# A change to a kernel

A Trainium2 kernel in raw Bass. Each change is traced through the code before it is run; then its result is given, and at the end why.

## The inputs

The reference program's inputs, by name, type and shape:

~~~text
L0_attn_x: float32 [4, 1024, 256]
L0_attn_w_q: float32 [256, 256]
L0_attn_w_k: float32 [256, 64]
L0_attn_w_v: float32 [256, 64]
L0_attn_w_o: float32 [256, 256]
L0_attn_attn_norm_w: float32 [256]
L0_attn_moe_norm_w: float32 [256]
L0_attn_gate_w: float32 [256, 8]
L0_attn_w1: float32 [8, 256, 128]
L0_attn_w3: float32 [8, 256, 128]
L0_attn_w2: float32 [8, 128, 256]
L0_ffn_gate_w: float32 [704, 256]
L0_ffn_up_w: float32 [704, 256]
L0_ffn_down_w: float32 [256, 704]
L0_ffn_gate_s: float32 [704]
L0_ffn_up_s: float32 [704]
L0_ffn_down_s: float32 [256]
~~~

## The kernel

This version passes the check below. Parts that the changes do not touch are left out, as marked.

~~~python
from contextlib import ExitStack
import numpy as np
import concourse.bass as bass
from concourse import mybir
P = 128
F32 = mybir.dt.float32
F32R = mybir.dt.float32r
BF16 = mybir.dt.bfloat16
ALU = mybir.AluOpType
ACT = mybir.ActivationFunctionType
AX_X = mybir.AxisListType.X
B, L, D = 4, 1024, 256
NH, NKV, HD = 16, 4, 16
NE, INTER = 8, 128
FI = 704
EPS = 1e-5
SCALE = HD ** -0.5
ROPE_BASE = 10000.0
TILES = L // P
CH = 512
CHUNKS = L // CH
CT = CH // P
KD = D // P
FM = -(-FI // P)
FIP = FM * P
GH = NH // NKV
QK = (NH + NKV) * HD
QKV = QK + NKV * HD
NEG = -1e30
TERMS = [(0, 0), (0, 1), (1, 0), (1, 1), (0, 2), (2, 0)]
SROWS = len(TERMS) * HD
MROWS = 3
QH = NH // 2
VW = 32
def smax_units(c):
    units = []
    for qt in range(c * CT, (c + 1) * CT):
        for k0 in range(0, (qt + 1) * P, CH):
            kn = min(CH, (qt + 1) * P - k0)
            n = min(GH, CH // kn)
            units += [(qt, list(range(j, j + n)), k0, kn) for j in range(0, GH, n)]
    return units
GROUPS = [(g, c) for c in range(CHUNKS) for g in range(NKV)]
def turn_of(g, c):
    return c * NKV + g
def attention_plan():
    todo, due = [], []
    for g, c in GROUPS:
        for u in range(len(smax_units(c))):
            todo.append(("max", g, c, u))
            due = [(n - 1, s) for n, s in due]
            todo += [s for n, s in due if n == 0]
            due = [(n, s) for n, s in due if n]
        due.append((MROW_BEHIND, ("mrow", g, c)))
    last_row = due[-1][1]
    plan, todo = todo[:LEAD], todo[LEAD:]
    steps = [(g, c, kt) for g, c in GROUPS for kt in range((c + 1) * CT)]
    cost = [(300 + CH - max(0, kt - c * CT) * P) if (g, c, kt) <= LAST_MAX or c == 0 or g < LAST_MAX[0] else 0
            for g, c, kt in steps]
    total, spent = sum(cost), 0
    for (g, c, kt), w in zip(steps, cost):
        before = GROUPS[turn_of(g, c) - 1] if (g, c) != (0, 0) else None
        plan.append(("score", g, c, kt))
        if kt:
            plan.append(("value", g, c, kt - 1))
        elif before:
            plan.append(("value", *before, (before[1] + 1) * CT - 1))
        if kt == 2 and before:
            plan.append(("turn", *before))
        plan += BESIDE_SCORES.get((g, c, kt), [])
        plan += todo[len(todo) * spent // total:len(todo) * (spent + w) // total]
        spent += w
        if (g, c, kt) == LAST_ROW:
            plan.append(last_row)
    plan.append(("value", NKV - 1, CHUNKS - 1, CHUNKS * CT - 1))
    plan.append(("turn", NKV - 1, CHUNKS - 1))
    return plan
LEAD = 41
MROW_BEHIND = 4
LAST_MAX = (NKV - 2, 1, 4)
LAST_ROW = (NKV - 2, 1, 5)
SLOTS = 5
NORM_JOBS = 4
BESIDE_SCORES = {
    (0, 1, 3): [("ao", 0, 0)], (0, 1, 4): [("ao_lo", 0, 0)], (0, 1, 5): [("ao", 0, 1)], (0, 1, 6): [("ao_lo", 0, 1)],
    (0, 1, 7): [("wo", 0, 0), ("resx", 0, 0)],
    (1, 1, 0): [("res", 0, 0)], (1, 1, 1): [("stt", 0, 0)], (1, 1, 3): [("wo", 0, 1), ("resx", 0, 1)],
    (1, 1, 4): [("res", 0, 1)], (1, 1, 5): [("stt", 0, 1)], (1, 1, 6): [("r2", 0)], (1, 1, 7): [("hm", 0, 0)],
    (2, 1, 0): [("hm", 0, 1)], (2, 1, 3): [("hmt", 0, 0)], (2, 1, 4): [("hmt_lo", 0, 0)], (2, 1, 5): [("hmt", 0, 1)],
    (2, 1, 6): [("hmt_lo", 0, 1)], (2, 1, 7): [("lg", 0)],
    (3, 1, 3): [("lt", 0), ("route", 0, 0)], (3, 1, 4): [("route", 0, 1)], (3, 1, 5): [("e", 0), ("route", 0, 2)],
    (3, 1, 6): [("route", 0, 3)], (3, 1, 7): [("ct", 0), ("ct_out", 0)],
}
BESIDE_EXPERTS = {
# ... lines 95 to 105 left out
EARLY_FROM, EARLY = 6, 6
def early_steps(plan, j):
    lead = [s for s in plan if s[0] != "score"][:next(n for n, s in enumerate(plan) if s[0] == "score")]
    part = lead[EARLY * (j - EARLY_FROM):EARLY * (j - EARLY_FROM + 1)] if j >= EARLY_FROM else []
    return part[:2], part[2:]
def micro_steps(steps):
    main, side, out = [], [], []
    for s in steps:
        if s[0] == "score":
            main += [s + (0,), s + (1,)]
        elif s[0] == "value":
            main.append(s)
        else:
            side.append(s)
    for n, s in enumerate(main):
        out += [s] + side[len(side) * n // len(main):len(side) * (n + 1) // len(main)]
    return out if main else side
def segments(plan):
    cuts = [n for n, s in enumerate(plan) if s[0] == "score"] + [len(plan)]
    return [plan[:cuts[0]]] + [plan[a:b] for a, b in zip(cuts, cuts[1:])]
class Count:
    def __init__(self, sem, per, base=0):
        self.sem, self.per, self.base = sem, per, base
    def at(self, b, k):
        return b * self.per + (k + self.base)
def build(nc, x, w_q, w_k, w_v, w_o, attn_w, moe_w, gate_w, w1, w3, w2,
          fg_w, fu_w, fd_w, fg_s, fu_s, fd_s, cos2, sin2, out):
    plan = attention_plan()
    units = [smax_units(c) for c in range(CHUNKS)]
    order = {}
    for step in plan:
        order[step] = sum(1 for s in order if s[0] == step[0])
    N_MAX, N_STEP = sum(1 for s in plan if s[0] == "max"), sum(1 for s in plan if s[0] == "score")
    N_HALF = NKV * CHUNKS
    spare = {s: n for n, s in enumerate(s for s in plan if s[0] in ("max", "mrow", "turn"))}
    N_SPARE = len(spare)
# ... lines 142 to 144 left out
    def bank_of(s):
        return 1 if s == last_turn else spare[s] % 2
    ctx = ExitStack()
    with ctx:
        def sb(name, shape, dt):
            return ctx.enter_context(nc.sbuf_tensor(name, shape, dt))
        def sem(name):
            return ctx.enter_context(nc.semaphore(name))
        def count(name, per, base=0):
            return Count(sem(name), per, base)
        def pair(name, shape):
            return [sb(name + "_hi", shape, F32R), sb(name + "_lo", shape, F32R)]
# ... lines 157 to 189 left out
        gsil = sb("gsil", [P, TILES, D], F32)
        vt = sb("vt", [P, TILES, NKV, VW], F32)
        mxa = sb("mxa", [P, 2, GH, TILES], F32)
        mxb = sb("mxb", [P, 2, GH, CT], F32)
# ... lines 194 to 204 left out
        def shared(*stages):
            made, sizes = [], []
            for stage in stages:
                with ExitStack() as here:
                    got, size = [], 0
                    for name, shape, dt in stage:
                        got.append(here.enter_context(nc.sbuf_tensor(name, shape, dt)))
                        size += int(np.prod(shape[1:])) * (2 if dt == BF16 else 4)
                made.append(got)
                sizes.append(size)
            ctx.enter_context(nc.sbuf_tensor("hold_" + stages[0][0][0], [P, max(sizes)], mybir.dt.uint8))
            return made
        ((stage_w,), (qs, ks), (aoT_hi, aoT_lo, hm, x1, lgT, sgm)) = shared(
            [("stage_w", [P, SLOTS, 2048], F32)],
            [("qs", [P, CHUNKS, NH, CH], BF16), ("ks", [P, NKV, L], BF16)],
            [("aoT_hi", [P, KD, CH], F32R), ("aoT_lo", [P, KD, CH], F32R),
             ("hm", [P, CT, D], F32), ("x1", [P, TILES, D], F32), ("lgT", [NE, CHUNKS, CH], F32), ("sgm", [P, 2, CH], F32)])
        ((pexp,), (xn, sgf, hd_hi, hd_lo), (_, gu_hi, gu_lo)) = shared(
            [("pexp", [P, 4, 2, CH], F32)],
            [("xn", [P, CT, D], F32), ("sgf", [P, 2, CH], F32),
             ("hd_hi", [P, 2, CH], F32R), ("hd_lo", [P, 2, CH], F32R)],
            [("below_gu", [P, CT, D], F32), ("gu_hi", [P, 3, CH], F32R), ("gu_lo", [P, 3, CH], F32R)])
        ((qkT,), (hmT_hi, hmT_lo)) = shared(
            [("qkT", [P, 9, L], BF16)],
            [("hmT_hi", [P, KD, L], F32R), ("hmT_lo", [P, KD, L], F32R)])
        ((ao, ot), (qk, ra, rb, rr)) = shared(
            [("ao", [P, TILES, D], F32), ("ot", [P, 2, CH], F32)],
            [("qk", [P, 4, QK], F32), ("ra", [P, 2, QK], F32), ("rb", [P, 2, QK], F32),
             ("rr", [P, 2, 3, P], F32)])
        low_row = sgf[0:1, 0, 0:P]
        gsT = gsil[:, :, :].rearrange("p t d -> p (t d)").rearrange("p (k l) -> p k l", k=KD)
        aoT, gu, hd, hmT = [aoT_hi, aoT_lo], [gu_hi, gu_lo], [hd_hi, hd_lo], [hmT_hi, hmT_lo]
        ps_spare = ctx.enter_context(nc.psum_tensor("ps_spare", [P, 2, 512], F32))
        ps_main = ctx.enter_context(nc.psum_tensor("ps_main", [P, 4, 512], F32))
        ps_acc = ctx.enter_context(nc.psum_tensor("ps_acc", [P, 2, 512], F32))
        w_in = [sem(f"w_in{i}") for i in range(SLOTS)]
        norm_in = sem("norm_in")
        x_second = [sem(f"x_second{i}") for i in range(4)]
        small_in = sem("small_in")
        ffn_low_max = sem("ffn_low_max")
        low_max_in = sem("low_max_in")
        low_flag = sem("low_flag")
        w_hi_done = sem("w_hi_done")
# ... lines 248 to 267 left out
        parts_out = count("parts_out", TILES)
        stack_in = [[count(f"stack_in{a}{c}", 16 * len(TERMS) * (2 - a)) for c in range(CHUNKS)] for a in range(2)]
        fg_ps = count("fg_ps", CHUNKS * FM)
        fu_ps = count("fu_ps", CHUNKS * FM)
# ... lines 272 to 285 left out
        exp_done = count("exp_done", 2 * N_STEP)
        N_DIAG = NKV * CHUNKS * CT
        tri_done = count("tri_done", 2 * N_DIAG)
        pv_done = count("pv_done", N_STEP)
# ... lines 290 to 309 left out
        N_EX = CHUNKS * NE
# ... lines 311 to 325 left out
        DCHAIN, PCHAIN = DCHAIN_PER, PCHAIN_PER
        x_v = x.rearrange("b (t p) d -> b p t d", p=P)
        out_v = out.rearrange("b (t p) d -> b p t d", p=P)
        staged = [
            ("wqkv", wqkv, KD * QKV, "norm_a"),
            ("fgate", fgate, KD * FIP, None),
            ("fup", fup, KD * FIP, None),
            ("fdown", fdown, FM * D, None),
            ("wo", wo, KD * D, None),
            ("wgate", wgate, KD * NE, "norm_m"),
            ("wg1", wg1, KD * NE * INTER, "norm_m"),
            ("wu3", wu3, KD * NE * INTER, "norm_m"),
            ("wd2", wd2, NE * D, None),
        ]
        LOADS = {"wqkv": 3, "fgate": 1, "fup": 1, "fdown": 2, "wo": 1, "wgate": 1,
                 "wg1": KD, "wu3": KD, "wd2": 1}
        SLOT_OF = {name: n % SLOTS for n, (name, *_) in enumerate(staged)}
        def landed(name):
            n = [s[0] for s in staged].index(name)
            return 16 * sum(LOADS[staged[m][0]] for m in range(n % SLOTS, n + 1, SLOTS))
        def flat(t):
            return t[:, :, :].rearrange("p a b -> p (a b)") if len(t.shape) == 3 else \
                t[:, :, :, :].rearrange("p a b c -> p (a b c)")
        def turned(half, src):
            views = []
            for k in range(KD):
                i, o = src[:, k * QKV:(k + 1) * QKV], half[:, k, :]
                for a in range(2):
                    c = slice(a * P, (a + 1) * P)
                    views.append((o[:, c].rearrange("p (r h) -> p r h", r=HD), i[:, c].rearrange("p (h r) -> p r h", r=HD), k))
                c = slice(NH * HD, QK)
                views.append((o[:, c].rearrange("p (r h) -> p r h", r=HD), i[:, c].rearrange("p (h r) -> p r h", r=HD), k))
                views.append((o[:, QK:QKV], i[:, QK:QKV], k))
            return views
        def split_views(name, half, src):
            if name == "wqkv":
                return [(o, i, norm_a[:, k:k + 1]) for o, i, k in turned(half, src)]
            if name in ("wgate", "wg1", "wu3"):
                n = src.shape[1] // KD
                return [(flat(half)[:, k * n:(k + 1) * n], src[:, k * n:(k + 1) * n], norm_m[:, k:k + 1])
                        for k in range(KD)]
            return [(flat(half), src, None)]
        def blocks(t):
            return (t[:, 0:NH * HD].rearrange("p (a r h) -> p a r h", a=2, r=HD),
                    t[:, NH * HD:QK].rearrange("p (a r h) -> p a r h", a=1, r=HD))
        def gate_bank(c, u):
            return ps_main[:, 2 + u, :] if c else ps_spare[:, 1, :]
        def side(kind, c, n=0):
            if c:
                return ps_spare[:, 1, :]
            if kind in ("lt", "ct"):
                return ps_spare[:, 0, :]
            return ps_acc[:, {"ao": 1, "wo": 1 - n, "hmt": 1, "lg": 1}[kind], :]
        def wait_apart(eng, sem, value):
            if not isinstance(value, int):
                value = eng.to_reg(value)
                eng.wait_ge(consts, 1)
            eng.wait_ge(sem, value)
        block = ctx.enter_context(nc.Block())
        @block.sync
        def _(sp):
            for i in range(4):
                sp.dma_start(xr[:, i, :], x_v[0, :, i, :]).then_inc(x_in[i].sem, 16)
            sp.dma_start(norm_a[:, :], attn_w.rearrange("(k p) -> p k", p=P),
# ... lines 390 to 392 left out
            def second_chunk():
                for i in range(4):
                    sp.dma_start(gsil[:, i, :], x_v[0, :, 4 + i, :]).then_inc(x_second[i], 16)
            def small():
                sp.dma_start(cos_t[:, :, :], cos2.rearrange("(t p) n -> p t n", p=P)).then_inc(small_in, 16)
                sp.dma_start(down_s[:, :], fd_s.rearrange("(k p) -> p k", p=P),
                             allow_slow_non_contiguous=True).then_inc(small_in, 16)
                sp.dma_start(sin_t[:, :, :], sin2.rearrange("(t p) n -> p t n", p=P)).then_inc(small_in, 16)
                for t, s in ((scale_g, fg_s), (scale_u, fu_s)):
                    sp.dma_start(t[:, 0:FM - 1], s[0:(FM - 1) * P].rearrange("(m p) -> p m", p=P),
                                 allow_slow_non_contiguous=True).then_inc(small_in, 16)
                    n = FI - (FM - 1) * P
                    sp.dma_start(t[0:n, FM - 1:FM], s[(FM - 1) * P:FI].rearrange("(m p) -> p m", m=1),
                                 allow_slow_non_contiguous=True).then_inc(small_in, 16)
# ... lines 407 to 457 left out
            def body(b, last):
# ... lines 459 to 463 left out
                for c in range(CHUNKS):
                    wait_apart(sp, parts_out.sem, parts_out.at(b, (c + 1) * CT))
                    for a in range(2):
                        for t, (qp, kp) in enumerate(TERMS):
                            r, x = slice(t * HD, (t + 1) * HD), slice(c * CH, (c + 1) * CH)
                            if a == 0:
                                sp.dma_start(ks[r, :, x], qkT[P - NKV * HD:P, 3 * kp + 2, x])\
                                    .then_inc(stack_in[a][c].sem, 16)
                            sp.dma_start(qs[r, c, a * QH:(a + 1) * QH, :], qkT[:, 3 * qp + a, x])\
                                .then_inc(stack_in[a][c].sem, 16)
                for s in plan:
                    if s[0] == "mrow":
# ... lines 476 to 493 left out
        def _(pool):
            def stage(name, k):
                return stage_w[:, SLOT_OF[name], 0:k * (FIP if k == KD else D)].rearrange("p (k n) -> p k n", k=k)
# ... lines 497 to 502 left out
            def link(ins):
                n[0] += 1
                ins.then_inc(pchain0, 1)
                pool.wait_ge(pchain0, n[0])
# ... lines 507 to 510 left out
            def factors(b, c, link):
                t = slice(c * CT, (c + 1) * CT)
                wait_apart(pool, st_done.sem, st_done.at(b, c + 1))
                link(nc.gpsimd.tensor_scalar(ptmp[:, 0:CT], mv[:, t, 1], EPS, None, ALU.add))
                link(nc.gpsimd.tensor_tensor(rstd[:, t], ptmp[:, 0:CT], half_neg[:, 0:CT], ALU.pow))
                link(nc.gpsimd.tensor_tensor(nmr[:, t], mv[:, t, 0], rstd[:, t], ALU.mult))
                nc.gpsimd.tensor_scalar(nmr[:, t], nmr[:, t], -1.0, None, ALU.mult).then_inc(rstd_done.sem, 1)
                link(nc.gpsimd.tensor_tensor(ptmp[:, 4:8], rstd[:, t], rstd[:, t], ALU.mult))
                link(nc.gpsimd.tensor_tensor(ptmp[:, 4:8], ptmp[:, 4:8], mv[:, t, 1], ALU.mult))
                link(nc.gpsimd.tensor_scalar(ptmp[:, 4:8], ptmp[:, 4:8], EPS, None, ALU.add))
                nc.gpsimd.tensor_tensor(ratt[:, t], ptmp[:, 4:8], half_neg[:, 0:CT], ALU.pow)\
                    .then_inc(ratt_done.sem, 1)
# ... lines 523 to 540 left out
            def body(b):
                k = [0]
                def link(ins):
                    k[0] += 1
                    ins.then_inc(pchain, 1)
                    wait_apart(pool, pchain, b * PCHAIN + k[0])
                def rope(i):
                    pool.wait_ge(qkv_out.sem, qkv_out.at(b, i + 1))
                    if i >= 2:
                        pool.wait_ge(rope_done.sem, rope_done.at(b, i - 1))
                    cos = cos_t[:, i, :].rearrange("p (a r h) -> p a r h", a=1, h=1)
                    for o, s in zip(blocks(ra[:, i % 2, :]), blocks(qk[:, i % 4, :])):
                        last = nc.gpsimd.tensor_tensor(o, s, cos.to_broadcast(list(o.shape)), ALU.mult)
                    last.then_inc(ra_done.sem, 1)
                def pool_side(steps):
                    for kind, *at in steps:
                        if kind == "r2":
                            c, = at
                            pool.wait_ge(st2_done.sem, st2_done.at(b, c + 1))
                            link(nc.gpsimd.tensor_tensor(ptmp2[:, c, :], mv2[:, c, :, 0], mv2[:, c, :, 0], ALU.mult))
                            link(nc.gpsimd.tensor_tensor(ptmp2[:, c, :], ptmp2[:, c, :], mv2[:, c, :, 1], ALU.add))
                            link(nc.gpsimd.tensor_scalar(ptmp2[:, c, :], ptmp2[:, c, :], EPS, None, ALU.add))
                            nc.gpsimd.tensor_tensor(r2[:, c, :], ptmp2[:, c, :], half_neg[:, 0:CT], ALU.pow)\
                                .then_inc(r2_done.sem, 1)
                        elif kind == "stats":
                            factors(b, at[0], link)
                def ones_below_k():
                    pool.wait_ge(w_lo_done, len(staged))
                    pool.wait_ge(flo_done.sem, flo_done.at(b, TILES))
                    pool.wait_ge(ra_done.sem, ra_done.at(b, TILES))
                    nc.gpsimd.memset(ks[SROWS:SROWS + MROWS, :, :], 1.0).then_inc(ones_done, 1)
                    pool.wait_ge(ones_done, 1)
                rope(0)
                rope(1)
                for j in range(CHUNKS * FM):
                    for i in (2 * j + 2, 2 * j + 3):
                        if i < TILES:
                            rope(i)
                    if b == 0 and j == TILES:
                        ones_below_k()
                    pool.wait_ge(fhi_done.sem, fhi_done.at(b, j + 1))
                    if j >= 2:
                        pool.wait_ge(fd_ps.sem, fd_ps.at(b, j - 1))
                    nc.gpsimd.tensor_tensor(hd_lo[:, j % 2, :], sgf[:, j % 2, :], hd_hi[:, j % 2, :].bitcast(F32),
                                            ALU.subtract).then_inc(flo_done.sem, 1)
                for s in late:
                    pool_side([s])
                    if s[0] == "score" and s[3] >= s[2] * CT:
                        for pr in range(2):
                            n = 2 * order[s] + pr
                            wait_apart(pool, exp_done.sem, exp_done.at(b, n + 1))
                            v = pexp[:, n % 4, :, 0:P]
                            nc.gpsimd.affine_select(out=v, in_=v, compare_op=ALU.is_ge, fill=0.0, base=0,
                                                    pattern=[[0, 2], [1, P]], channel_multiplier=-1)\
                                .then_inc(tri_done.sem, 1)
                for n in range(N_EX):
                    pool_side(BESIDE_EXPERTS.get((n, "a"), []))
                    pool.wait_ge(mhi_done.sem, mhi_done.at(b, n + 1))
                    if n >= 3:
                        pool.wait_ge(md_ps.sem, md_ps.at(b, n - 2))
                    nc.gpsimd.tensor_tensor(gu_lo[:, n % 3, :], sgm[:, n % 2, :], gu_hi[:, n % 3, :].bitcast(F32),
                                            ALU.subtract).then_inc(mlo_done.sem, 1)
                    pool_side(BESIDE_EXPERTS.get((n, "b"), []))
                assert k[0] == PCHAIN, k[0]
            for b in range(B):
                body(b)
        @block.scalar
        def _(act):
            def take_norm(b, q, bank):
                c, k = divmod(q, KD)
                act.wait_ge(xt_ps.sem, xt_ps.at(b, q + 1))
                nc.scalar.activation(xnT[0][:, k, c * CH:(c + 1) * CH], ps_spare[:, bank, :], ACT.Copy)\
                    .then_inc(xhi_done.sem, 1)
            def high(n):
                name, halves, cols, _ = staged[n]
                act.wait_ge(w_in[n % SLOTS], landed(name))
                for o, i, factor in split_views(name, halves[0], stage_w[:, n % SLOTS, 0:cols]):
                    last = nc.scalar.activation(o, i, ACT.Copy, scale=1.0 if factor is None else factor)
                last.then_inc(w_hi_done, 1)
            act.wait_ge(norm_in, 16 * 2)
# ... lines 621 to 630 left out
            def preload(n, function):
                nc.scalar.activation(unread[:, n:n + 1], half_neg[:, 0:1], function)
            def body(b):
                def take_qkv(i):
                    act.wait_ge(qkv_ps.sem, qkv_ps.at(b, i + 1))
                    if i >= 4:
                        act.wait_ge(parts_ps.sem, parts_ps.at(b, i - 3))
                    if i == 0:
                        act.wait_ge(ratt_done.sem, ratt_done.at(b, 0))
                    nc.scalar.activation(qk[:, i % 4, :], ps_spare[:, 0, 0:QK], ACT.Copy, scale=ratt[:, i:i + 1])
                    nc.scalar.activation(vt[:, i, :, 0:HD],
                                         ps_spare[:, 0, QK:QKV].rearrange("p (h e) -> p h e", e=HD),
                                         ACT.Copy, scale=ratt[:, i:i + 1]).then_inc(qkv_out.sem, 1)
                def part_hi(i):
                    act.wait_ge(parts_ps.sem, parts_ps.at(b, i + 1))
                    nc.scalar.activation(qkT[:, 0:3, i * P:(i + 1) * P],
                                         ps_spare[:, 1, 0:3 * P].rearrange("p (a t) -> p a t", a=3), ACT.Copy)\
                        .then_inc(phi_done.sem, 1)
                def part_mid(i):
                    act.wait_ge(pr_done.sem, pr_done.at(b, i + 1))
                    nc.scalar.activation(qkT[:, 3:6, i * P:(i + 1) * P], rr[:, i % 2, :, :], ACT.Copy)\
                        .then_inc(pmid_done.sem, 1)
                def ffn_tail(c):
                    act.wait_ge(fd_ps.sem, fd_ps.at(b, (c + 1) * FM))
                    if c == 0:
                        wait_apart(act, fin_done.sem, fin_done.at(b, 0))
                    for k in range(KD):
                        last = nc.scalar.activation(gsT[:, k, c * CH:(c + 1) * CH], ps_acc[:, k, :], ACT.Silu,
                                                    scale=down_s[:, k:k + 1])
                    last.then_inc(gsil_done.sem, 1)
# ... lines 661 to 663 left out
                for j in range(CHUNKS * FM):
# ... lines 665 to 674 left out
                    if j >= 2:
                        act.wait_ge(flo_done.sem, flo_done.at(b, j - 1))
                    nc.scalar.activation(sgf[:, j % 2, :], ps_main[:, j % 2, :], ACT.Silu, scale=scale_g[:, m:m + 1])\
                        .then_inc(fsil_done.sem, 1)
                    if 1 <= j <= TILES // 2:
# ... lines 680 to 688 left out
                ffn_tail(CHUNKS - 1)
                preload(1, ACT.Exp)
                def act_side(steps):
                    for kind, *at in steps:
# ... lines 693 to 709 left out
                        elif kind == "e":
                            c, = at
                            act.wait_ge(d_done.sem, d_done.at(b, c + 1))
                            nc.scalar.activation(rs[:, 5, :], rs[:, 4, :], ACT.Exp).then_inc(e_done.sem, 1)
                        elif kind == "ct_out":
                            c, = at
                            act.wait_ge(ct_ps.sem, ct_ps.at(b, c + 1))
                            nc.scalar.activation(cT[0:3 * NE, c, :],
                                                 side("ct", c)[0:3 * NE, :].bitcast(BF16)[:, 0:CH], ACT.Copy)\
                                .then_inc(ct_done.sem, 1)
                        elif kind == "xt":
                            take_norm(b, at[0], 1)
                for s in late:
                    act_side([s])
                    if s[0] == "score":
                        _, g, c, kt = s
                        q0 = max(0, kt - c * CT) * P
                        w = CH - q0
                        for pr in range(2):
                            n = 2 * order[s] + pr
                            act.wait_ge(st_ps.sem, st_ps.at(b, n + 1))
                            if order[s] >= 2:
                                act.wait_ge(pv_done.sem, pv_done.at(b, order[s] - 1))
                            nc.scalar.activation(pexp[:, n % 4, :, 0:w], ps_main[:, 2 * pr:2 * pr + 2, 0:w], ACT.Exp,
                                                 scale=SCALE).then_inc(exp_done.sem, 1)
                    if s[0] == "value" and s[3] == (s[2] + 1) * CT - 1:
                        _, g, c, kt = s
                        h = turn_of(g, c)
                        act.wait_ge(pv_done.sem, pv_done.at(b, order[s] + 1))
                        if h >= 2:
                            act.wait_ge(max_ps.sem, max_ps.at(b, spare[("turn", *GROUPS[h - 2])] + 1))
                        nc.scalar.activation(ot[:, h % 2, :], ps_acc[:, h % 2, :], ACT.Copy).then_inc(ot_done.sem, 1)
                for n in range(N_EX):
                    act.wait_ge(mg_ps.sem, mg_ps.at(b, n + 1))
                    if n >= 2:
                        act.wait_ge(mlo_done.sem, mlo_done.at(b, n - 1))
                    nc.scalar.activation(sgm[:, n % 2, :], ps_main[:, n % 2, :], ACT.Silu).then_inc(msil_done.sem, 1)
                    act_side(BESIDE_EXPERTS.get((n, "a"), []))
                    act.wait_ge(mh_done.sem, mh_done.at(b, n + 1))
                    if n >= 3:
                        act.wait_ge(md_ps.sem, md_ps.at(b, n - 2))
                    nc.scalar.activation(gu_hi[:, n % 3, :], sgm[:, n % 2, :], ACT.Copy).then_inc(mhi_done.sem, 1)
# ... lines 752 to 755 left out
        def _(dve):
            def stats(c, src, got, link):
                for t in range(CT):
                    got(c * CT + t)
                    last = nc.vector.bn_stats(st6[:, t, :], src[:, t, :])
                link(last, wait_apart)
                for t in range(CT):
                    last = nc.vector.bn_aggr(mv[:, c * CT + t, :], st6[:, t, :])
                last.then_inc(st_done.sem, 1)
            def normalise(b, c, src=xr):
                dve.wait_ge(rstd_done.sem, rstd_done.at(b, c + 1))
                if c:
                    dve.wait_ge(xt_ps.sem, xt_ps.at(b, KD))
                for t in range(CT):
                    i = c * CT + t
                    nc.vector.tensor_scalar(xn[:, t, :], src[:, t, :], rstd[:, i:i + 1], nmr[:, i:i + 1],
                                            ALU.mult, ALU.add).then_inc(x_used.sem, 1)
            def norm_low(b, q, bank):
                c, k = divmod(q, KD)
                t = slice(c * CH, (c + 1) * CH)
                dve.wait_ge(xhi_done.sem, xhi_done.at(b, q + 1))
                nc.vector.tensor_tensor(xnT[1][:, k, t], ps_spare[:, bank, :], xnT[0][:, k, t].bitcast(F32),
                                        ALU.subtract).then_inc(xlo_done.sem, 1)
            linked = [0]
            def link(ins, wait):
                linked[0] += 1
                ins.then_inc(dchain0, 1)
                wait(dve, dchain0, linked[0])
            def low(n):
                name, halves, cols, _ = staged[n]
                src = stage_w[:, n % SLOTS, 0:cols]
                dve.wait_ge(w_hi_done, n + 1)
                for (o, i, factor), (hi, _, _) in zip(split_views(name, halves[1], src), split_views(name, halves[0], src)):
                    if factor is None:
                        last = nc.vector.tensor_tensor(o, i, hi.bitcast(F32), ALU.subtract)
                    else:
                        last = nc.vector.scalar_tensor_tensor(out=o, in0=i, scalar=factor, in1=hi.bitcast(F32),
                                                              op0=ALU.mult, op1=ALU.subtract)
                last.then_inc(w_lo_done, 1)
            def first_x(t):
                dve.wait_ge(x_in[t].sem if t < 4 else x_second[t - 4], 16)
# ... lines 797 to 823 left out
            def body(b):
                k = [0]
                def link(ins, wait=None):
                    k[0] += 1
                    ins.then_inc(dchain, 1)
                    if wait:
                        wait(dve, dchain, b * DCHAIN + k[0])
                    else:
                        dve.wait_ge(dchain, b * DCHAIN + k[0])
                def got_x(n):
                    dve.wait_ge(x_in[n % 4].sem, x_in[n % 4].at(b, 16 * (n // 4 + 1)))
# ... lines 835 to 853 left out
                def part_rest(i):
                    dve.wait_ge(phi_done.sem, phi_done.at(b, i + 1))
                    if i >= 2:
                        dve.wait_ge(parts_out.sem, parts_out.at(b, i - 1))
                    nc.vector.tensor_tensor(rr[:, i % 2, :, :], ps_spare[:, 1, 0:3 * P].rearrange("p (a t) -> p a t", a=3),
                                            qkT[:, 0:3, i * P:(i + 1) * P], ALU.subtract).then_inc(pr_done.sem, 1)
                def part_low(i):
                    dve.wait_ge(pmid_done.sem, pmid_done.at(b, i + 1))
                    t = slice(i * P, (i + 1) * P)
                    nc.vector.tensor_tensor(qkT[:, 6:9, t], rr[:, i % 2, :, :], qkT[:, 3:6, t], ALU.subtract)\
                        .then_inc(parts_out.sem, 1)
# ... lines 865 to 931 left out
                def wide(v):
                    return v.rearrange("p (t a) -> p t a", a=1).to_broadcast([P, CT, NE])
# ... lines 934 to 970 left out
                def add_moe(c):
                    dve.wait_ge(md_ps.sem, md_ps.at(b, (c + 1) * NE))
                    for u in range(2):
                        i = c * CT + 2 * u
                        v = x1[:, i:i + 2, :].rearrange("p t d -> p (t d)")
                        last = nc.vector.tensor_tensor(v, v, ps_acc[:, u, :], ALU.add)
                    last.then_inc(moe_added.sem, 1)
                def finish(c, u):
                    i = c * CT + 2 * u
                    v = x1[:, i:i + 2, :].rearrange("p t d -> p (t d)")
                    dve.wait_ge(moe_added.sem, moe_added.at(b, c + 1))
                    dve.wait_ge(gt_ps.sem, gt_ps.at(b, 2 * c + u + 1))
                    nc.vector.tensor_tensor(v, v, gate_bank(c, u), ALU.mult).then_inc(gmul_done.sem, 1)
                    dve.wait_ge(gmul_done.sem, gmul_done.at(b, 2 * c + u + 1))
                    n = 2 * TILES + i
                    got_x(n)
                    got_x(n + 1)
                    nc.vector.tensor_tensor(v, v, xr[:, n % 4:n % 4 + 2, :].rearrange("p t d -> p (t d)"), ALU.add)\
                        .then_inc(fin_done.sem, 1)
# ... lines 990 to 1035 left out
                def residual_x(c, u):
                    i = c * CT + 2 * u
                    for n in (i, i + 1):
                        got_x(n)
                        nc.vector.tensor_scalar(x1[:, n, :], xr[:, n % 4, :], rstd[:, n:n + 1], nmr[:, n:n + 1],
                                                ALU.mult, ALU.add).then_inc(x_used.sem, 1)
                def residual(c, u):
                    i = c * CT + 2 * u
                    dve.wait_ge(x_used.sem, x_used.at(b, i + 2))
                    dve.wait_ge(wo_ps.sem, wo_ps.at(b, 2 * c + u + 1))
                    v = x1[:, i:i + 2, :].rearrange("p t d -> p (t d)")
                    nc.vector.tensor_tensor(v, v, side("wo", c, u), ALU.add).then_inc(x1_done.sem, 1)
                def residual_stats(c, u):
                    i = c * CT + 2 * u
                    dve.wait_ge(x1_done.sem, x1_done.at(b, 2 * c + u + 1))
                    nc.vector.bn_stats(st6[:, 2 * u, :], x1[:, i, :])
                    last = nc.vector.bn_stats(st6[:, 2 * u + 1, :], x1[:, i + 1, :])
                    if u:
                        link(last, wait_apart)
                        for t in range(CT):
                            last = nc.vector.bn_aggr(mv2[:, c, t, :], st6[:, t, :])
                        last.then_inc(st2_done.sem, 1)
# ... lines 1058 to 1079 left out
        def _(pe):
            def three(out_ap, a, bb, a_sel, b_sel, ks, first=True, last=True, without=None):
                passes = {None: ((0, 0), (0, 1), (1, 0)), "a": ((0, 0), (0, 1)), "b": ((0, 0), (1, 0))}[without]
                todo = [(k, x, y) for k in ks for x, y in passes]
                for n, (k, x, y) in enumerate(todo):
                    ins = nc.tensor.matmul(out_ap, a_sel(a[x], k), b_sel(bb[y], k), start=first and n == 0,
                                           stop=last and n == len(todo) - 1, skip_group_check=True)
                return ins
            def turn_norm(b, q, bank):
                c, k = divmod(q, KD)
                pe.wait_ge(x_used.sem, x_used.at(b, TILES + (c + 1) * CT))
                for t in range(CT):
                    last = nc.tensor.transpose(ps_spare[:, bank, t * P:(t + 1) * P], xn[:, t, k * P:(k + 1) * P],
                                               ident[:, :])
                last.then_inc(xt_ps.sem, 1)
# ... lines 1095 to 1101 left out
            def body(b, whole):
                def project(i):
                    if i == 0:
                        pe.wait_ge(xlo_done.sem, xlo_done.at(b, 0))
                    else:
                        pe.wait_ge(qkv_out.sem, qkv_out.at(b, i))
                    three(ps_spare[:, 0, 0:QKV], xnT, wqkv, lambda t, k: t[:, k, i * P:(i + 1) * P],
                          lambda t, k: t[:, k, :], range(KD)).then_inc(qkv_ps.sem, 1)
                def turn_parts(i):
                    pe.wait_ge(rope_done.sem, rope_done.at(b, i + 1))
                    if i:
                        pe.wait_ge(pr_done.sem, pr_done.at(b, i))
                    for n, at in enumerate((0, P, QK - P)):
                        last = nc.tensor.transpose(ps_spare[:, 1, n * P:(n + 1) * P], qk[:, i % 4, at:at + P],
                                                   ident[:, :])
                    last.then_inc(parts_ps.sem, 1)
                loaded = set()
                def bank_free(s):
                    n = spare[s]
                    if n == 0:
                        pe.wait_ge(pr_done.sem, pr_done.at(b, TILES))
                    elif n >= 2:
                        pe.wait_ge(max_used.sem, max_used.at(b, n - 1))
                def spare_step(s):
                    if s[0] == "max":
                        _, g, c, u = s
                        if (g * GH // QH, c) not in loaded:
                            loaded.add((g * GH // QH, c))
                            here = stack_in[g * GH // QH][c]
                            pe.wait_ge(here.sem, here.at(b, here.per))
                        qt, heads, k0, kn = units[c][u]
                        bank_free(s)
# ... lines 1134 to 1161 left out
                def pe_side(steps):
                    for kind, *at in steps:
                        if kind == "ao":
                            c, k = at
                            if k == 0:
                                pe.wait_ge(w_lo_done, len(staged))
                                pe.wait_ge(max_used.sem, max_used.at(b, spare[("turn", NKV - 1, c)] + 1))
                            else:
                                pe.wait_ge(aolo_done.sem, aolo_done.at(b, c * KD + k))
# ... lines 1171 to 1261 left out
                for j in range(CHUNKS * FM):
# ... lines 1263 to 1267 left out
                    three(ps_main[:, j % 2, :], fgate, xnT, w_of, x_of, range(KD),
                          without="a" if whole else None).then_inc(fg_ps.sem, 1)
                    if 1 <= j <= TILES // 2:
                        turn_parts(2 * j - 2)
# ... lines 1272 to 1277 left out
                    elif j >= 2:
                        pe.wait_ge(fh_done.sem, fh_done.at(b, j - 1))
                    three(ps_main[:, 2 + j % 2, :], fup, xnT, w_of, x_of, range(KD),
                          without="a" if whole else None).then_inc(fu_ps.sem, 1)
                    if 1 <= j <= TILES // 2:
                        turn_parts(2 * j - 1)
# ... lines 1284 to 1288 left out
                for s in [m for seg in segments(late) for m in micro_steps(seg)]:
                    if s[0] == "score":
                        _, g, c, kt, pr = s
                        q0 = max(c * CH, kt * P)
                        w = (c + 1) * CH - q0
                        n = 2 * order[s[:4]] + pr
                        if n == 0:
                            pe.wait_ge(ones_done, 1)
                        if kt == 0 and pr == 0:
                            h = turn_of(g, c)
                            pe.wait_ge(mrow_in[h % 2].sem, mrow_in[h % 2].at(b, 16 * (h // 2 + 1)))
# ... lines 1300 to 1303 left out
                        for j in range(2):
                            ins = nc.tensor.matmul(ps_main[:, 2 * pr + j, 0:w],
                                                   ks[0:SROWS + MROWS, g, kt * P:(kt + 1) * P],
                                                   qs[0:SROWS + MROWS, c, g * GH + 2 * pr + j, CH - w:CH],
                                                   start=True, stop=True)
                        ins.then_inc(st_ps.sem, 1)
                    elif s[0] == "value":
                        _, g, c, kt = s
                        n = order[("score", g, c, kt)]
                        h = turn_of(g, c)
                        q0 = max(0, kt - c * CT) * P
                        if kt >= c * CT:
                            pe.wait_ge(tri_done.sem, tri_done.at(b, 2 * (h * CT + kt - c * CT) + 2))
                        else:
                            pe.wait_ge(exp_done.sem, exp_done.at(b, 2 * n + 2))
                        if kt == 0:
                            if h >= 2:
                                pe.wait_ge(ot_done.sem, ot_done.at(b, h - 1))
                            if (g, c) == (1, 1):
                                pe.wait_ge(x1_done.sem, x1_done.at(b, 1))
                            elif (g, c) == (2, 1):
                                pe.wait_ge(x1_done.sem, x1_done.at(b, 2))
                            elif (g, c) == (3, 1):
                                pe.wait_ge(lg_out.sem, lg_out.at(b, 1))
                            elif h == 0:
                                pe.wait_ge(gsil_done.sem, gsil_done.at(b, CHUNKS))
                        for j in range(GH):
                            ins = nc.tensor.matmul(ps_acc[j * VW:(j + 1) * VW, h % 2, q0:CH], vt[:, kt, g, :],
                                                   pexp[:, (2 * n + j // 2) % 4, j % 2, 0:CH - q0],
                                                   start=(kt == 0), stop=(kt == (c + 1) * CT - 1),
                                                   skip_group_check=True)
                        ins.then_inc(pv_done.sem, 1)
                    else:
                        spare_step(s)
                        pe_side([s])
                def gate(n):
                    c, e = divmod(n, NE)
                    if n == 0:
                        pe.wait_ge(w_lo_done, len(staged))
                        pe.wait_ge(exp_done.sem, exp_done.at(b, 2 * N_STEP))
                    elif n >= 2:
                        pe.wait_ge(msil_done.sem, msil_done.at(b, n - 1))
                    if e == 0:
                        pe.wait_ge(hmlo_done.sem, hmlo_done.at(b, (c + 1) * KD))
                    three(ps_main[:, n % 2, :], wg1, hmT, lambda a, k: a[:, k, e, :],
                          lambda a, k: a[:, k, c * CH:(c + 1) * CH], range(KD)).then_inc(mg_ps.sem, 1)
                def up(n):
                    c, e = divmod(n, NE)
                    if n >= 2:
                        pe.wait_ge(mu_used.sem, mu_used.at(b, n - 1))
                    three(ps_main[:, 2 + n % 2, :], wu3, hmT, lambda a, k: a[:, k, e, :],
                          lambda a, k: a[:, k, c * CH:(c + 1) * CH], range(KD)).then_inc(mu_ps.sem, 1)
                def weights(n):
                    c, e = divmod(n, NE)
                    if e == 0:
                        pe.wait_ge(ct_done.sem, ct_done.at(b, c + 1))
                    if n:
                        pe.wait_ge(mh_done.sem, mh_done.at(b, n))
                    nc.tensor.matmul(ps_spare[:, 0, :], pick[:, e, :], cT[:, c, :], start=True, stop=True)\
                        .then_inc(wb_ps.sem, 1)
                def down2(n):
                    c, e = divmod(n, NE)
                    pe.wait_ge(mlo_done.sem, mlo_done.at(b, n + 1))
                    if n == 0:
                        pe.wait_ge(ot_done.sem, ot_done.at(b, N_HALF))
                    elif e == 0:
                        pe.wait_ge(moe_added.sem, moe_added.at(b, c))
                    for t in range(CT):
                        ins = three(ps_acc[:, t // 2, t % 2 * D:(t % 2 + 1) * D], gu, wd2,
                                    lambda a, k: a[:, n % 3, t * P:(t + 1) * P], lambda a, k: a[:, e, :], [0],
                                    first=(e == 0 and t % 2 == 0), last=(e == NE - 1))
                    ins.then_inc(md_ps.sem, 1)
# ... lines 1376 to 1401 left out
DCHAIN_PER = 78
PCHAIN_PER = 18
_INS = ['L0_attn_x', 'L0_attn_w_q', 'L0_attn_w_k', 'L0_attn_w_v', 'L0_attn_w_o', 'L0_attn_attn_norm_w',
        'L0_attn_moe_norm_w', 'L0_attn_gate_w', 'L0_attn_w1', 'L0_attn_w3', 'L0_attn_w2', 'L0_ffn_gate_w',
        'L0_ffn_up_w', 'L0_ffn_down_w', 'L0_ffn_gate_s', 'L0_ffn_up_s', 'L0_ffn_down_s']
_TURNED = ('L0_ffn_gate_w', 'L0_ffn_up_w', 'L0_ffn_down_w')
def rope_tables():
    half = HD // 2
    inv = (np.float32(1.0) / np.float32(ROPE_BASE) ** (np.arange(half, dtype=np.float32) / np.float32(half)))
    ang = np.arange(L, dtype=np.float32)[:, None] * inv.astype(np.float32)[None, :]
    c, s = np.cos(ang).astype(np.float32), np.sin(ang).astype(np.float32)
    return np.repeat(c, 2, axis=1), np.stack([-s, s], axis=-1).reshape(L, HD)
def kernel(**inputs):
# ... lines 1415 to 1420 left out
    for name in _INS:
# ... lines 1422 to 1424 left out
        args.append(nc.dram_tensor(f"in_{name}_dram", a.shape, _mybir.dt.from_np(a.dtype), kind="ExternalInput").ap())
    for name, a in zip(("cos", "sin"), rope_tables()):
        arrays[f"in_{name}_dram"] = a
        args.append(nc.dram_tensor(f"in_{name}_dram", a.shape, _mybir.dt.from_np(a.dtype), kind="ExternalInput").ap())
    out = nc.dram_tensor("out_0_dram", (B, L, D), _mybir.dt.float32, kind="ExternalOutput").ap()
# ... lines 1430 to 1433 left out
~~~

## The check

Each version is built for the chip and then run in the instruction-level simulator with its race detector on. The run must end, and the outputs must be finite and agree with the reference within bounds. A version can fail by a data race, a semaphore race, a deadlock, NaN or inf, wrong values, a read of memory that it has not written, or a refusal by the build. The simulator fills memory that was never written with NaN and refuses most reads of bytes that still belong to an earlier tile.

## Change 1, to the kernel above

~~~diff
--- before.py
+++ after.py
@@ -61,10 +61,10 @@
     for (g, c, kt), w in zip(steps, cost):
         before = GROUPS[turn_of(g, c) - 1] if (g, c) != (0, 0) else None
         plan.append(("score", g, c, kt))
-        if kt:
-            plan.append(("value", g, c, kt - 1))
-        elif before:
-            plan.append(("value", *before, (before[1] + 1) * CT - 1))
+        if kt % 2 == 0:
+            last = (g, c, kt) if kt else (*before, (before[1] + 1) * CT) if before else None
+            if last:
+                plan += [("value", *last[:2], last[2] - 2), ("value", *last[:2], last[2] - 1)]
         if kt == 2 and before:
             plan.append(("turn", *before))
         plan += BESIDE_SCORES.get((g, c, kt), [])
@@ -72,7 +72,7 @@
         spent += w
         if (g, c, kt) == LAST_ROW:
             plan.append(last_row)
-    plan.append(("value", NKV - 1, CHUNKS - 1, CHUNKS * CT - 1))
+    plan += [("value", NKV - 1, CHUNKS - 1, CHUNKS * CT - n) for n in (2, 1)]
     plan.append(("turn", NKV - 1, CHUNKS - 1))
     return plan
 LEAD = 41
@@ -224,9 +224,10 @@
             [("xn", [P, CT, D], F32), ("sgf", [P, 2, CH], F32),
              ("hd_hi", [P, 2, CH], F32R), ("hd_lo", [P, 2, CH], F32R)],
             [("below_gu", [P, CT, D], F32), ("gu_hi", [P, 3, CH], F32R), ("gu_lo", [P, 3, CH], F32R)])
-        ((qkT,), (hmT_hi, hmT_lo)) = shared(
+        ((qkT,), (hmT_hi, hmT_lo), (pexp_more,)) = shared(
             [("qkT", [P, 9, L], BF16)],
-            [("hmT_hi", [P, KD, L], F32R), ("hmT_lo", [P, KD, L], F32R)])
+            [("hmT_hi", [P, KD, L], F32R), ("hmT_lo", [P, KD, L], F32R)],
+            [("pexp_more", [P, 2, KD, CHUNKS, CH], F32)])
         ((ao, ot), (qk, ra, rb, rr)) = shared(
             [("ao", [P, TILES, D], F32), ("ot", [P, 2, CH], F32)],
             [("qk", [P, 4, QK], F32), ("ra", [P, 2, QK], F32), ("rb", [P, 2, QK], F32),
@@ -368,6 +369,9 @@
         def blocks(t):
             return (t[:, 0:NH * HD].rearrange("p (a r h) -> p a r h", a=2, r=HD),
                     t[:, NH * HD:QK].rearrange("p (a r h) -> p a r h", a=1, r=HD))
+        def exps(n):
+            n %= 6
+            return pexp[:, n, :, :] if n < 4 else pexp_more[:, n - 4, :, CHUNKS - 1, :]
         def gate_bank(c, u):
             return ps_main[:, 2 + u, :] if c else ps_spare[:, 1, :]
         def side(kind, c, n=0):
@@ -589,7 +593,7 @@
                         for pr in range(2):
                             n = 2 * order[s] + pr
                             wait_apart(pool, exp_done.sem, exp_done.at(b, n + 1))
-                            v = pexp[:, n % 4, :, 0:P]
+                            v = exps(n)[:, :, 0:P]
                             nc.gpsimd.affine_select(out=v, in_=v, compare_op=ALU.is_ge, fill=0.0, base=0,
                                                     pattern=[[0, 2], [1, P]], channel_multiplier=-1)\
                                 .then_inc(tri_done.sem, 1)
@@ -728,9 +732,12 @@
                         for pr in range(2):
                             n = 2 * order[s] + pr
                             act.wait_ge(st_ps.sem, st_ps.at(b, n + 1))
-                            if order[s] >= 2:
-                                act.wait_ge(pv_done.sem, pv_done.at(b, order[s] - 1))
-                            nc.scalar.activation(pexp[:, n % 4, :, 0:w], ps_main[:, 2 * pr:2 * pr + 2, 0:w], ACT.Exp,
+                            if n == 4:
+                                for here in (stack_in[0][1], stack_in[1][1]):
+                                    act.wait_ge(here.sem, here.at(b, here.per))
+                            if order[s] >= 3:
+                                act.wait_ge(pv_done.sem, pv_done.at(b, order[s] - 2))
+                            nc.scalar.activation(exps(n)[:, :, 0:w], ps_main[:, 2 * pr:2 * pr + 2, 0:w], ACT.Exp,
                                                  scale=SCALE).then_inc(exp_done.sem, 1)
                     if s[0] == "value" and s[3] == (s[2] + 1) * CT - 1:
                         _, g, c, kt = s
@@ -1329,7 +1336,7 @@
                                 pe.wait_ge(gsil_done.sem, gsil_done.at(b, CHUNKS))
                         for j in range(GH):
                             ins = nc.tensor.matmul(ps_acc[j * VW:(j + 1) * VW, h % 2, q0:CH], vt[:, kt, g, :],
-                                                   pexp[:, (2 * n + j // 2) % 4, j % 2, 0:CH - q0],
+                                                   exps(2 * n + j // 2)[:, j % 2, 0:CH - q0],
                                                    start=(kt == 0), stop=(kt == (c + 1) * CT - 1),
                                                    skip_group_check=True)
                         ins.then_inc(pv_done.sem, 1)
~~~

### Trace

1. The hunks, in order.
 - `attention_plan` loop: values are appended in pairs at even `kt`. This moves the PE's use of `ps_acc`, and also the scalar queue's `ot` copy, which follows plan order.
 - Plan tail: two closing values instead of one.
 - `shared`: a third stage, `pexp_more` `[P, 2, KD, CHUNKS, CH]` F32, over `qkT` and `hmT_hi/lo`.
 - New `exps(n)`: six slots, four in `pexp` and two in `pexp_more`.
 - Pool `affine_select`: its operand goes through `exps`.
 - Scalar exp: a new wait at `n == 4` on `stack_in[0][1]` and `stack_in[1][1]`. The `pv_done` wait changes from `order-1` with order >= 2 to `order-2` with order >= 3. The output is `exps(n)`.
 - PE value matmul: the moving operand is `exps(2 * n + j // 2)`.

2. Plan completeness. For (0,0), `kt=0` has no `before`, so nothing is added. `kt=2` adds values 0 and 1; `kt=4` does not exist when c=0. At (1,0,0), `last = (0,0,4)` gives values 2 and 3. For (0,1), `kt` = 2, 4, 6 give 0 to 5, and (1,1,0) gives 6 and 7 through `(before[1]+1)*CT = 8`. The tail adds (3,1,6) and (3,1,7). All 4*4 + 4*8 = 48 values appear once, in score order, so `order` of a value equals `order` of its score. Every group has an even step count, so global parity equals `kt` parity.

3. Slot reuse. Score m writes slots (2m)%6 and (2m+1)%6, last used by score m-3. `pv_done.at(b, order[s] - 2)` means that values 0..m-3 are complete. For m=3: n=6 goes to slot 0, the wait is for 1, and value 0 is done. For m=47: n=94 and 95 go to slots 4 and 5, the wait is for 45, and values 0..44 are done; value 44 read slots 88%6=4 and 5. PE reads `exps(2n + j//2)`, the same index. It reads `0:CH-q0`, exactly the `w` columns that were written, so no unwritten column is touched.

4. Does pairing make a cycle? Exp m needs value m-3. For even m, value m-3 is in segment m-2. For odd m, it is in segment m-1. Both precede score m on the PE. Value m-1 in segment m needs exp m-1, which needs value m-4: issued in segment m-2 (m even). Diagonal values need `tri_done`, which Pool gives after exp in plan order. The lines between 1300 and 1303, the PE's wait before overwriting `ps_main`, are left out. That bank reuse can need only score m-1's exp, obtainable by the same argument. No loop appears.

5. The scalar queue at a group change: plan (1,0,0) is score, value 2, value 3. The scalar engine does both exps of the score, then at value 3 waits `pv_done.at(b, 4)`. The PE micro order is score halves, then both values, with exp 3 and tri already obtainable. The copy then proceeds, and score 5 finds exp 4 done. At the tail, the wait is for 48 and the PE issues values 46 and 47 with exps finished. This closes too.

6. `ps_acc` ownership, since values of a group now start at `kt=2` and not at 1. Group h writes bank h%2; first use waits `ot_done` h-1, meaning copies 0..h-2.
 - ao(0,0) at (0,1,3) uses bank 1. Turn (3,0), at (0,1,2), consumes `ot` of h=3; its own wait is in the omitted part of `spare_step`, and its plan position is unchanged.
 - wo(0,0) at (0,1,7) uses bank 1. `res` at (1,1,0) reads it, and (1,1)'s first value, now at (1,1,2), waits `x1_done` 1.
 - wo(0,1) at (1,1,3) uses bank 0, after h=4's last values at (1,1,0). `x1_done` 2 comes from (1,1,4), before (2,1).
 - hmt and lg use bank 1 in (2,1,3..7). (3,1) waits `lg_out` 1.
 Starts moved later and last values stay at the next `kt=0`, so no value intrudes on a borrowed bank.

7. Do micro steps slide a turn ahead of the values it needs? In segment `kt=2`, `main` has four entries and a turn may come before the new group's values. The turn needs `before`, whose last values were in segment `kt=0`. It does not depend on this segment's pair.

8. The bytes of `pexp_more`. Its size is 2*2*2*512*4 = 16384, against 18432 for `qkT`, so there is no growth. Slot i, half k, index 1 lies at 8192i + 4096k + 2048, length 2048. `hmT_hi` starts at 0 and `hmT_lo` at 8192, with 4096 per k. Thus the slot is exactly `hmT[i][:, k, CH:L]`. The hmt steps in `BESIDE_SCORES` are all for c=0, columns 0:CH, at 8192i + 4096k + 0..2048. These are disjoint from both slots, so attention-time `hmT` writes and the lg reads do not touch them.

9. Does `qkT` still have readers at n=4? Rows of `qkT` are 2048 bytes, so the slots cover rows 1, 3, 5 and 7 for both chunks of tokens. The new wait covers both chunk 1 stacks at full counts: 192 for a=0 and 96 for a=1. The Trainium skill's DMA page says that only the full count shows that everything has landed, and these are full counts. Chunk 0's copies count on semaphores of their own, which are looked at next.

10. Chunk 0 stacks. Units per group at c=0 number 1+2+4+4 = 11. `LEAD` = 41 plan entries hold at least 38 maxes, so group 2's (maxes 22 to 32) are inside. `spare_step` waits `stack_in[0][0]` at group 0 and `stack_in[1][0]` at group 2, each at `here.per`, before any score. The scalar engine waits `st_ps.at(b, 5)` before the n=4 write, and that PE increment follows those waits. The chunk 0 reads are therefore ordered.

11. Writers of `qkT`: the SP queue waits `parts_out` for 8 tiles before the chunk 1 DMAs. DVE `part_low` increments it after reading rows 3:6 and writing 6:9, and after the earlier `pr_done` and `pmid_done` links. The new scalar wait inherits all this. Can it hang? SP issues both chunks' stacks before its plan loop, with no wait on exps in the printed lines. The omitted lines at 459 to 463 precede chunk 0 as well, which the PE already requires. No.

12. Later overwriting. Chunk 1 `hmT` is not scheduled beside scores; its `BESIDE_EXPERTS` placement is left out. The scalar engine enters experts only after the last `ot` copy waited for 48 values. PE transposes feeding the chunk 1 halves would follow all values in queue order, and the TensorE page states that matmuls complete in program order. Next batch's `qkT` writes come after the `hmT` use. `gu_hi` over `pexp` follows the same final wait.

13. Operand legality. `exps(n)` has shape [P,2,512] with strides 1024 and 1 for the extra slots. Dim 0 carries the partitions and everything stays inside the tensor. The scalar output is [P,2,w], Pool gets [P,2,128] for pattern `[[0,2],[1,P]]`, and PE gets a contiguous F32 row matching `vt`. All are SBUF, so Pool is allowed. Indices are Python integers.

14. Weighing: no fault was found in printed code. The riskiest access is the n=4 exp write over live `qkT` rows. It and the wider writes after it are closed by `act.wait_ge(here.sem, here.at(b, here.per))` for chunk 1 and, through `st_ps`, by the PE's `stack_in` waits for chunk 0. Residual risk sits in omitted side steps and the PE's `ps_main` wait. The forecast is that the check passes.

Verdict before the run: it passes the check (chance of passing: 88 in 100).

### Result

The version passed the check. It also gave the right result on a Trainium2 chip.

## Why change 1 passed

A near version failed with a data race:

~~~text
RaceCondition: Single-core race (core 0)
WRITE(pexp_more) without proper synchronization with prior op READ(qkT) that updates stack_in11 to 80, but this WRITE only waited on stack_in11 >= 0. The prior op is SDMA packets on HWDGE queue of SP (qSPDynamicHW) engines 0,1,2,3,4,5,6,7,8,9,10,11,12,13,14,15 (#70 on engine 0).
Prior Instruction I-141 :  SP DMACopy out=[dt.bfloat16@qs_set+1060864:[[16384, 16], [512, 8], [1, 512]]] in=[dt.bfloat16@qkT_set+1536:[[9216, 128], [1, 1], [1, 512]]] queue=qSPDynamicHW mode=Copy oob_is_err=True cce_op=AluOpType.bypass single_packet=False ant_dge_precooked=False  update:S[stack_in11]+=16
[cut]
~~~

From that version to this one:

~~~diff
--- before.py
+++ after.py
@@ -733,4 +733,7 @@
                             n = 2 * order[s] + pr
                             act.wait_ge(st_ps.sem, st_ps.at(b, n + 1))
+                            if n == 4:
+                                for here in (stack_in[0][1], stack_in[1][1]):
+                                    act.wait_ge(here.sem, here.at(b, here.per))
                             if order[s] >= 3:
                                 act.wait_ge(pv_done.sem, pv_done.at(b, order[s] - 2))
~~~

The easiest place to break was a write into `pexp_more`. It reuses the bytes of `qkT`, which the SP queue's stacking DMAs still read. Score order 2, pair 0 gives `n == 4`; the whole slot `exps(4)`, of which this write fills only columns 0:256, spans bytes 2048 to 4095 and 6144 to 8191, which are rows 1 and 3 of `qkT`.

The near version lacked the wait. Its message names a read of `qkT_set+1536`, which is row 1, tokens 512 up, with `stack_in11` going to 80. That is the fifth of six a=1 copies, term (0, 2), inside chunk 1. The write had only waited for `stack_in11 >= 0`, because nothing before it on the scalar queue had required chunk 1's a=1 stack.

The added `act.wait_ge(here.sem, here.at(b, here.per))` asks for 192 on `stack_in[0][1]` and 96 on `stack_in[1][1]`, so every chunk 1 copy has landed. Chunk 0's reads are ordered through `st_ps`, since the PE waited on both chunk 0 semaphores within the `LEAD` steps.

The deciding rule comes from the DMA skill page: only the full increment shows that a DMA's data has landed. The message supplies the missing order. Slot reuse holds too: order m waits for m-2 values, and the slots repeat after three scores. The chip's right result was given separately from the simulator pass.

The trace in hindsight. The forecast was right. Steps 9 and 10 decided it: rows 1, 3, 5 and 7, full counts 192 and 96, and 38 maxes plus 3 mrows in the 41 lead entries all recount correctly. One remark in step 1 is false but harmless: the scalar queue's `ot` copy does not move, since each group's last value stays in the segment of the next group's `kt=0` score, or at the tail, so the copy keeps its place among the exps. Step 4's "can need only score m-1's exp" was a guess about left-out lines, and step 12's order for chunk 1 `hmT` rested on a placement not printed. Step 6 also leaned on omitted waits for the borrowed `ps_acc` banks. The pass settles these doubts for the simulator, and the chip gave the right result. The near version's message confirms that the wait examined in step 9 is needed.

To carry over. When new buffers are laid over a tensor that DMAs still read, map each engine write, not only the first, to its bytes and check that its engine is ordered, directly or through another engine, after the completion of every DMA reading them, as a wait for the full count shows, later chunks included.
